# A change to a kernel

A Trainium2 kernel in raw Bass. Each change is traced through the code before it is run; then its result is given, and at the end why.

## The inputs

From the reference program:

~~~python
kernel_name = 'mk_xattn_ffn_d2_seqx_r4_e4d80d'
~~~

The reference program's inputs, by name, type and shape:

~~~text
x: float32 [2, 1024, 256]
ctx_768: float32 [2, 77, 192]
mask_BxS2_bk0: bool [2, 77]
L0_xattn_Wq: float32 [256, 256]
L0_xattn_bq: float32 [256]
L0_xattn_Wk: float32 [192, 256]
L0_xattn_bk: float32 [256]
L0_xattn_Wv: float32 [192, 256]
L0_xattn_bv: float32 [256]
L0_xattn_Wo: float32 [256, 256]
L0_xattn_bo: float32 [256]
L0_ffn_W1: float32 [1024, 256]
L0_ffn_b1: float32 [1024]
L0_ffn_W2: float32 [256, 1024]
L0_ffn_b2: float32 [256]
L1_xattn_ln_x_g: float32 [192]
L1_xattn_ln_x_b: float32 [192]
L1_xattn_ln_l_g: float32 [256]
L1_xattn_ln_l_b: float32 [256]
L1_xattn_qn_g: float32 [64]
L1_xattn_kn_g: float32 [64]
L1_xattn_Wq: float32 [256, 256]
L1_xattn_Wkv: float32 [512, 192]
L1_xattn_Wlkv: float32 [512, 256]
L1_xattn_Wo: float32 [256, 256]
L1_xattn_bo: float32 [256]
L1_ffn_gate_w: float32 [8, 256]
L1_ffn_gate_b: float32 [8]
L1_ffn_w1: float32 [8, 256, 1024]
L1_ffn_b1: float32 [8, 1024]
L1_ffn_w3: float32 [8, 256, 1024]
L1_ffn_b3: float32 [8, 1024]
L1_ffn_w2: float32 [8, 512, 256]
L1_ffn_b2: float32 [8, 256]
L1_ffn_sw1: float32 [256, 1024]
L1_ffn_sb1: float32 [1024]
L1_ffn_sw3: float32 [256, 1024]
L1_ffn_sb3: float32 [1024]
L1_ffn_sw2: float32 [512, 256]
L1_ffn_sb2: float32 [256]
~~~

## The kernel

This version passes the check below. Parts that the changes do not touch are left out, as marked.

~~~python
import concourse.bass as bass
from concourse import mybir
from contextlib import ExitStack
import numpy as np
_INS = ['x', 'ctx_768', 'mask_BxS2_bk0', 'L0_xattn_Wq', 'L0_xattn_bq', 'L0_xattn_Wk', 'L0_xattn_bk', 'L0_xattn_Wv',
        'L0_xattn_bv', 'L0_xattn_Wo', 'L0_xattn_bo', 'L0_ffn_W1', 'L0_ffn_b1', 'L0_ffn_W2', 'L0_ffn_b2',
        'L1_xattn_ln_x_g', 'L1_xattn_ln_x_b', 'L1_xattn_ln_l_g', 'L1_xattn_ln_l_b', 'L1_xattn_qn_g', 'L1_xattn_kn_g',
        'L1_xattn_Wq', 'L1_xattn_Wkv', 'L1_xattn_Wlkv', 'L1_xattn_Wo', 'L1_xattn_bo', 'L1_ffn_gate_w', 'L1_ffn_gate_b',
        'L1_ffn_w1', 'L1_ffn_b1', 'L1_ffn_w3', 'L1_ffn_b3', 'L1_ffn_w2', 'L1_ffn_b2', 'L1_ffn_sw1', 'L1_ffn_sb1',
        'L1_ffn_sw3', 'L1_ffn_sb3', 'L1_ffn_sw2', 'L1_ffn_sb2']
class Chain:
    def __init__(self, eng, sem):
        self.eng, self.sem, self.base, self.n, self.at, self.per = eng, sem, 0, 0, None, 0
    def loop(self, at, per):
        self.at, self.per, self.n = at, per, 0
    def done(self, turns):
        assert self.n == self.per, (self.n, self.per)
        self.base += turns * self.per
        self.at, self.n = None, 0
    def __call__(self, instruction):
        instruction.then_inc(self.sem, 1)
        self.n += 1
        if self.at is None:
            self.base, self.n = self.base + 1, 0
            self.eng.wait_ge(self.sem, self.base)
# ... lines 26 to 32 stand in the diff
    SK, DC = ins['ctx_768'].shape[1:]
    T = B * S // P
    TB = S // P
    KC = D // P
    SKB = B * SK
    HID = ins['L0_ffn_W1'].shape[0]
    HC = HID // P
    DH = ins['L1_xattn_qn_g'].shape[0]
    NH = D // DH
    QKV = 3 * D
    E = ins['L1_ffn_gate_w'].shape[0]
    I2 = ins['L1_ffn_w1'].shape[2]
    I = I2 // 2
    IC = I // P
# ... lines 47 to 49 left out
    DA = DH + 1
# ... lines 51 to 53 left out
    BIG = 1e30
    ALPHA, LIMIT = 1.702, 7.0
    WEXP = 2 * KC * I2 + IC * D
    OFF1, OFF3, OFF2 = 0, KC * I2, 2 * KC * I2
    SHARED = E
    SHARED_AT = E - 1
    NB = 2 * I2 + D
    ctx = ExitStack()
    with ctx:
        ctx.enter_context(nc.allow_non_contiguous_dma(reason="short bias columns"))
        def sb(name, shape, dt=f32):
            return ctx.enter_context(nc.sbuf_tensor(name, shape, dt))
        def sem(name):
            return ctx.enter_context(nc.semaphore(name))
        moe_in = nc.dram_tensor("moe_in", (SLOTS * P, D), f32, kind="Internal").ap()
        moe_x = nc.dram_tensor("moe_x", (T * P, D), f32, kind="Internal").ap()
# ... lines 70 to 75 stand in the diff
        class Words:
            def __init__(self, buf, at, end):
                self.buf, self.at, self.end = buf, at, end
            def take(self, n, parts=None, dt=None):
                a, words = self.at, n if dt is None else (n + 1) // 2
                self.at += words
                assert self.at <= self.end, (self.at, self.end)
                v = self.buf[:, a:a + words]
                if dt is not None:
                    v = v.bitcast(dt)
                return v if parts is None else v.rearrange("p (a b) -> p a b", a=parts)
        scr = Words(wexp, WEXP, SHARED_AT * WEXP)
        qkv = scr.take(T * QKV, T)
        mark = scr.at
        scr.at = WEXP
        w1_raw = scr.take(HC * D, HC)
        w2_raw = scr.take(KC * HID, KC)
        w1T = scr.take(KC * HID, KC, bf16)
        w2T = scr.take(HC * D, HC, bf16)
        b1_all = scr.take(HID)
        h_f = [scr.take(HID) for _ in range(2)]
        h_q = [scr.take(HID, dt=bf16) for _ in range(2)]
        h_qT = [scr.take(HID, HC, bf16) for _ in range(2)]
        assert scr.at <= mark
# ... lines 100 to 136 stand in the diff
        xq = [ax.take(D, dt=bf16) for _ in range(2)]
        xqT = [ax.take(D, KC, bf16) for _ in range(2)]
        p0 = ax.take(4 * SK, 4)
        ckv = ax.take(B * 2 * D, B)
        b2_all, bo1_all, gate_raw = ax.take(D), ax.take(D), ax.take(D)[0:E]
        ax.at = 0
        x_in = [ax.take(D) for _ in range(2)]
# ... lines 144 to 153 left out
        ident = sb("ident", [P, P])
        ident_b = sb("ident_b", [P, P], bf16)
        ones = sb("ones", [P, P])
        ones_b = sb("ones_b", [P, P], bf16)
        before = sb("before", [P, P], bf16)
        bias_b = sb("bias_b", [96, NB], bf16)
        hot_sh = sb("hot_sh", [96, P], bf16)
        sm = Words(small, 0, 800)
        stats = sm.take(T * 6, T)
        mv = sm.take((T + B) * 2, T + B)
        root_a, root_s, root_t, rstd = (sm.take(T * 2 * NH + 2 * NH) for _ in range(4))
# ... lines 165 to 167 left out
        gateb = sb("gateb", [P, E])
        cols = sm.take(40)
        bk0, bv0, bq0 = cols[:, 0:2], cols[:, 2:4], cols[:, 4:6]
        lg, lb, xg, xb = cols[:, 6:8], cols[:, 8:10], cols[:, 10:12], cols[:, 12:14]
        qg, kg = cols[:, 14:15], cols[:, 15:16]
        wsum, wsc, winv = cols[:, 16:18], cols[:, 18:20], cols[:, 20:22]
        amax, aden, arow = cols[:, 22:24], cols[:, 24:26], cols[:, 26:28]
# ... lines 175 to 189 stand in the diff
        score, biased, sel, cum, pos, row, tmp8 = (rt.take(T * E, T) for _ in range(7))
        big1, big2 = rt.take(T * E * E, T * E), rt.take(T * E * E, T * E)
        sel_b, cum_b, inc_b = (rt.take(T * E, T, bf16) for _ in range(3))
        lower = rt.take(E * E, E)
        cnt, cnt_i, ntile, tend, tstart = (rt.take(E) for _ in range(5))
# ... lines 195 to 202 left out
        slot_i = sb("slot_i", [1, SLOTS], i32)
        hot = sb("hot", [96, SLOTS], bf16)
        eno_i = sb("eno_i", [P, 1], i32)
        eno = sb("eno", [P, 1])
        names = """ld_x ld_l0 ld_ffn ld_l1 ld_route ld_shared ld_e0 ld_mid ld_last const prep_full prep_free
            root_in root_out chain chain_pool
# ... lines 209 to 215 stand in the diff
        s = {n: sem(n) for n in names}
        st_in = [sem(f"ym_in{u}") for u in range(2)]
        mnames = "xin xinT_full xinT prod lifted gated sigd lined hid hT_full hT y ysb hot yout".split()
        m = [{n: sem(f"m{k}_{n}") for n in mnames} for k in range(2)]
# ... lines 220 to 224 left out
        W = ins
# ... lines 226 to 231 left out
        def _(sp):
            def load(dst, src, to):
                sp.dma_start(dst, src).then_inc(s[to], 16)
                NLD[to] = NLD.get(to, 0) + 16
# ... lines 236 to 249 left out
            load(wq_raw[:], W['L1_xattn_Wq'].rearrange("(t p) n -> p t n", p=P), 'ld_l1')
            load(wlkv_raw[:], W['L1_xattn_Wlkv'].rearrange("(t p) n -> p t n", p=P), 'ld_l1')
            load(wkv_raw[:], W['L1_xattn_Wkv'].rearrange("(t p) n -> p t n", p=P), 'ld_l1')
            load(wo_raw[:], W['L1_xattn_Wo'].rearrange("(t p) n -> p t n", p=P), 'ld_l1')
            for dst, w in ((lg, 'L1_xattn_ln_l_g'), (lb, 'L1_xattn_ln_l_b')):
                load(dst, W[w].rearrange("(c p) -> p c", p=P), 'ld_l1')
            for dst, w in ((xg, 'L1_xattn_ln_x_g'), (xb, 'L1_xattn_ln_x_b')):
# ... lines 257 to 265 stand in the diff
            def expert(at, w1, w3, w2, to):
                base = at * WEXP
                for off, w, c in ((OFF1, w1, KC), (OFF3, w3, KC), (OFF2, w2, IC)):
                    n = w.shape[-1]
                    load(wexp[:, base + off:base + off + c * n].rearrange("p (c n) -> p c n", c=c),
                         w.rearrange("(c p) n -> p c n", p=P), to)
            expert(SHARED_AT, W['L1_ffn_sw1'], W['L1_ffn_sw3'], W['L1_ffn_sw2'], 'ld_shared')
            expert(0, W['L1_ffn_w1'][0], W['L1_ffn_w3'][0], W['L1_ffn_w2'][0], 'ld_e0')
            sp.wait_ge(s['const'], 1)
# ... lines 275 to 287 left out
            sp.wait_ge(s['a_oT'], 1)
# ... lines 289 to 296 left out
            def tiles(k, n, src, dst):
                def turn(t, u, first):
                    if not first:
                        sp.wait_ge(m[k]['xinT_full'], t - 1)
                    sp.dma_start(x_in[u], src[bass.ds(t * P, P), :]).then_inc(m_x[k][u], 16)
                def store(t, u):
                    sp.wait_ge(m[k]['ysb'], t + 1)
                    sp.dma_start(dst[bass.ds(t * P, P), :], y_sb[u]).then_inc(m_st[k][u], 16)
# ... lines 305 to 310 left out
                done = (n - 2) // 2 * 2
# ... lines 312 to 325 left out
            for t in range(T):
# ... lines 327 to 330 left out
                if t >= 1:
                    sp.wait_ge(c_used, t)
                    sp.dma_start(outv[:, t - 1, :], x_sb[:, t - 1, :]).then_inc(c_out, 16)
            sp.wait_ge(c_used, T)
            sp.dma_start(outv[:, T - 1, :], x_sb[:, T - 1, :]).then_inc(c_out, 16)
            sp.wait_ge(c_out, 16 * T)
        @block.gpsimd
        def _(pool):
            g = nc.gpsimd
            link = Chain(pool, s['chain_pool'])
            g.memset(zeros[:], 0.0).then_inc(s['const'], 1)
# ... lines 342 to 353 left out
            g.iota(eno_i[:], pattern=[[0, 1]], base=0, channel_multiplier=1).then_inc(s['const'], 1)
            with pool.Fori(0, T) as t:
                pool.wait_ge(s['f_xq'], t + 1)
                g.tensor_tensor(x_sb[:, bass.ds(t, 1), :].rearrange("p a d -> p (a d)"),
                                x_sb[:, bass.ds(t, 1), :].rearrange("p a d -> p (a d)"),
                                b2_all[:], ALU.add).then_inc(s['f_b2'], 1)
            with pool.Fori(0, T) as t:
                pool.wait_ge(s['l_xh'], t + 1)
                g.tensor_tensor(x_sb[:, bass.ds(t, 1), :].rearrange("p a d -> p (a d)"),
                                x_sb[:, bass.ds(t, 1), :].rearrange("p a d -> p (a d)"),
# ... lines 364 to 382 stand in the diff
                    pool.wait_ge(s['r_xT'], i * 2 + u)
                    g.tensor_copy(xn[:, u, :], xm[:, bass.ds(i * 2 + u, 1), :].rearrange("p a d -> p (a d)"))\
                        .then_inc(s['r_x'], 1)
            link(g.memset(lower[:], 1.0))
# ... lines 387 to 400 left out
            def pick(t, u):
                g.tensor_copy(hot_t[u][0:96, :], hot[:, bass.ds(t, 1)].to_broadcast([96, P])).then_inc(m[1]['hot'], 1)
# ... lines 403 to 422 left out
        def _(pe):
            mm = nc.tensor.matmul
            tr = nc.tensor.transpose
            unit = [0]
            def bank():
# ... lines 428 to 431 left out
            pe.wait_ge(s['const'], 2)
# ... lines 433 to 470 left out
            mm(o[:, 0:2], ones[:], wsum, start=True, stop=True).then_inc(s['prep_full'], 1)
# ... lines 472 to 485 left out
            pe.wait_ge(s['ld_l1'], NLD['ld_l1'])
# ... lines 487 to 526 left out
            G = 4
            with pe.Fori(0, B) as b:
                with pe.Fori(0, TB // G) as j:
                    it = b * (TB // G) + j
                    pe.wait_ge(s['g_xn'], it + 1)
# ... lines 532 to 535 left out
                    pe.wait_ge(s['g_xnT'], it + 1)
# ... lines 537 to 542 left out
                    pe.wait_ge(s['g_p'], it + 1)
# ... lines 544 to 546 left out
                    pe.wait_ge(s['g_pT'], it + 1)
# ... lines 548 to 604 left out
            with pe.Fori(0, (T - 4) // 2) as i:
                for u in range(2):
                    proj_in(i * 2 + (3 + u), 1 - u)
                    proj(i * 2 + (2 + u), u, False)
# ... lines 609 to 685 stand in the diff
                    pe.wait_ge(s['r_x'], t + 1)
                    for kc in range(KC):
                        last = tr(pb[u][:, kc * P:(kc + 1) * P], xn[:, u, kc * P:(kc + 1) * P], ident[:])
                    last.then_inc(s['r_xT_full'], 1)
                    pe.wait_ge(s['r_xT'], t + 1)
                    for kc in range(KC):
                        last = mm(pb[2][:, bass.ds(t * E, E)], xnT[:, kc, u * P:(u + 1) * P], gateT[:, kc, :],
# ... lines 693 to 699 stand in the diff
            def mixture(k, n, where, hot_of):
                def bring(t, u, turn):
                    pe.wait_ge(m_x[k][u], turn * 16 + 16)
                    pe.wait_ge(m[k]['xinT'], t)
                    for kc in range(KC):
                        last = tr(pb[4][:, kc * P:(kc + 1) * P], x_in[u][:, kc * P:(kc + 1) * P], ident[:])
# ... lines 706 to 719 left out
                def second(t, u, at):
# ... lines 721 to 724 left out
                    mm(pb[6][:, 0:D], hot_of(u), bias_b[:, 2 * I2:NB], start=False, stop=True).then_inc(m[k]['y'], 1)
                def step(t, u, turn, first, more):
                    at = where(t)
                    at_before = None if first else where(t, True)
                    pe.wait_ge(m[k]['xinT'], t + 1)
                    if k == 1:
                        pe.wait_ge(m[k]['hot'], t + 1)
                    pe.wait_ge(m[k]['gated'], t)
                    product(t, u, 0, at)
                    if not first:
                        hidden_T(t - 1)
                    pe.wait_ge(m[k]['lined'], t)
                    product(t, u, 1, at)
                    if not first:
                        second(t - 1, 1 - u, at_before)
                    if more:
                        bring(t + 1, 1 - u, turn)
# ... lines 742 to 762 left out
        def _(act):
# ... lines 764 to 770 left out
            with act.Fori(0, T // 4) as it:
                act.wait_ge(s['g_xnT_full'], it + 1)
                a(xnT[:, 0, :], pb[0][:], ACT.Copy)
                a(xnT[:, 1, :], pb[1][:], ACT.Copy).then_inc(s['g_xnT'], 1)
                act.wait_ge(s['g_sh'], it + 1)
# ... lines 776 to 778 left out
            def ffn_T(t, u):
                act.wait_ge(s['f_xqT_full'], t + 1)
                a(xqT[u][:].rearrange("p a b -> p (a b)"), pb[7][:].bitcast(bf16)[:, 0:D], ACT.Copy).then_inc(s['f_xqT'], 1)
# ... lines 782 to 784 left out
            def ffn_quant(t, u):
                act.wait_ge(s['f_hqT_full'], t + 1)
                a(h_qT[u][:].rearrange("p a b -> p (a b)"), pb[4 + u][:].bitcast(bf16), ACT.Copy).then_inc(s['f_hqT'], 1)
# ... lines 788 to 800 left out
            def proj_T(t, u, first):
# ... lines 802 to 804 left out
                for kc in range(KC):
                    last = a(xnT[:, kc, u * P:(u + 1) * P], pb[0][:, kc * P:(kc + 1) * P], ACT.Identity,
                             scale=lg[:, kc:kc + 1], bias=lb[:, kc:kc + 1])
                last.then_inc(s['l_xT'], 1)
            def proj_qk(t, u):
                act.wait_ge(s['l_qkv'], t + 1)
                act.wait_ge(s['const'], 2)
# ... lines 812 to 815 left out
            with act.Fori(0, (T - 2) // 2) as i:
                for u in range(2):
                    proj_qk(i * 2 + u, u)
                    proj_T(i * 2 + (2 + u), u, False)
# ... lines 820 to 853 stand in the diff
                    t = i * 2 + u
                    act.wait_ge(s['r_xT_full'], t + 1)
                    for kc in range(KC):
                        last = a(xnT[:, kc, u * P:(u + 1) * P], pb[u][:, kc * P:(kc + 1) * P], ACT.Copy)
                    last.then_inc(s['r_xT'], 1)
            act.wait_ge(s['r_e'], 1)
            a(score[:], score[:], ACT.Exp).then_inc(s['r_exp'], 1)
            def mixture(k, n):
                def tokens(t, u):
                    act.wait_ge(m[k]['xinT_full'], t + 1)
                    a(x_inT[u][:].rearrange("p a b -> p (a b)"), pb[4][:, 0:D], ACT.Copy).then_inc(m[k]['xinT'], 1)
                def lifted(t, side):
                    act.wait_ge(m[k]['prod'], t * 2 + (1 + side))
                    act.wait_ge(m[k]['lined' if side else 'gated'], t)
                    a(lift[side], pb[2 * side + 1][:], ACT.Copy).then_inc(m[k]['lifted'], 1)
                def hidden(t):
                    act.wait_ge(m[k]['hT_full'], t + 1)
                    a(h_moeT[:].rearrange("p a b -> p (a b)"), pb[5][:], ACT.Copy).then_inc(m[k]['hT'], 1)
                def result(t, u, turn):
                    act.wait_ge(m_st[k][u], turn * 16)
                    act.wait_ge(m[k]['y'], t + 1)
                    a(y_sb[u], pb[6][:, 0:D], ACT.Copy).then_inc(m[k]['ysb'], 1)
                def step(t, u, turn, first, more):
                    lifted(t, 0)
                    if not first:
                        hidden(t - 1)
                    act.wait_ge(m[k]['gated'], t + 1)
                    a(sig, gate, ACT.Sigmoid, scale=ALPHA).then_inc(m[k]['sigd'], 1)
                    lifted(t, 1)
                    if not first:
                        result(t - 1, 1 - u, turn)
                    if more:
                        tokens(t + 1, 1 - u)
# ... lines 887 to 899 left out
        def _(ve):
# ... lines 901 to 918 left out
            ve.wait_ge(s['const'], 2)
# ... lines 920 to 935 left out
            v.tensor_scalar(root_a[:, 0:T + B], mv[:, :, 1], LN_EPS, None, ALU.add).then_inc(s['root_in'], 1)
# ... lines 937 to 942 left out
            flat = lambda ap: ap.rearrange("p a b -> p (a b)")
# ... lines 944 to 960 left out
            v.tensor_reduce(wsum[:, 1:2], w2_raw[:], AX.XY, ALU.add, apply_absolute_value=True).then_inc(s['f_pre'], 1)
# ... lines 962 to 978 left out
            for kc in range(KC):
                o = filled()
                free(v.tensor_copy(wT[:, kc, D:QKV], o[:]))
            for kc, n in ((0, P), (1, DCR)):
                o = filled()
                free(v.tensor_copy(wcT[0:n, kc, :], o[0:n, :]))
            for hp in range(NH // 2):
                o = filled()
# ... lines 987 to 993 stand in the diff
            free(v.tensor_scalar(ctxT[0:DCR, 1, :], o[0:DCR, SKB:2 * SKB], xg[0:DCR, 1:2], xb[0:DCR, 1:2], ALU.mult, ALU.add))
            for b in range(B):
                o = filled()
                free(v.tensor_copy(ckv[0:SK, b, :], o[0:SK, :]))
            ve.wait_ge(s['prep_free'], units[0])
            def tile(t):
                return x_sb[:, bass.ds(t, 1), :].rearrange("p a d -> p (a d)")
            def col(ap, t):
# ... lines 1002 to 1007 left out
            with ve.Fori(0, T // 4) as it:
# ... lines 1009 to 1012 left out
                ve.wait_ge(s['g_sc'], it + 1)
                sc = pb[2][:, 0:4 * SK].rearrange("p (a b) -> p a b", a=4)
                link(v.tensor_reduce(mx4, sc, AX.X, ALU.max))
                v.tensor_tensor(p0[:], sc, mx4.unsqueeze(2).to_broadcast([P, 4, SK]), ALU.subtract).then_inc(s['g_sh'], 1)
                ve.wait_ge(s['g_p'], it + 1)
                link(v.tensor_reduce(sums4, p0[:], AX.X, ALU.add))
                link(v.reciprocal(sums4, sums4))
                ve.wait_ge(s['g_pT_full'], it + 1)
                v.tensor_copy(p0T[0:SK, :], pb[3][0:SK, :]).then_inc(s['g_pT'], 1)
                ve.wait_ge(s['g_av'], it + 1)
# ... lines 1023 to 1031 left out
            v.tensor_scalar(root_a[:, 0:T], mv[:, 0:T, 1], LN_EPS, None, ALU.add).then_inc(s['root_in'], 1)
            norm(T, 0.0)
            def ffn_quantise(t, u):
# ... lines 1035 to 1041 left out
                v.tensor_scalar(xq[u][:], xn[:, u, :], MAGIC, QB, ALU.subtract, ALU.min).then_inc(s['f_xq'], 1)
# ... lines 1043 to 1048 left out
            def ffn_requantise(t, u):
# ... lines 1050 to 1056 left out
                v.tensor_scalar(h_q[u], h_f[u], MAGIC, QB, ALU.subtract, ALU.min).then_inc(s['f_hq'], 1)
# ... lines 1058 to 1088 left out
            v.tensor_scalar(root_a[:, 0:T], root_t[:, 0:T], LN_EPS, None, ALU.add).then_inc(s['root_in'], 1)
# ... lines 1090 to 1094 left out
            def proj_kept(t, u):
                ve.wait_ge(s['l_qkv'], t + 1)
                v.tensor_copy(qkv[:, bass.ds(t, 1), 2 * D:QKV].rearrange("p a d -> p (a d)"), pb[2 + 2 * u][:, 0:D]).then_inc(s['l_v'], 1)
# ... lines 1098 to 1117 left out
            link.done((T - 2) // 2)
            proj_kept(T - 2, 0)
            proj_kept(T - 1, 1)
            link(v.tensor_copy(mx4[:, 0:1], hden[:, 0:1]))
            v.tensor_scalar(root_a[:, 0:NSS], ss_l[:, 0:NSS], 1.0 / DH, None, ALU.mult).then_inc(s['root_in'], 1)
# ... lines 1123 to 1164 stand in the diff
                link.loop(t, 1)
                link(statistics(t))
            link.done(T)
            aggregate()
            v.tensor_scalar(root_a[:, 0:T], mv[:, 0:T, 1], LN_EPS, None, ALU.add).then_inc(s['root_in'], 1)
            norm(T, 0.0)
            ve.wait_ge(s['zero'], 16 * SLOTS)
            with ve.Fori(0, T) as t:
                normalise(xm[:, bass.ds(t, 1), :].rearrange("p a d -> p (a d)"), t).then_inc(s['r_norm'], 1)
# ... lines 1174 to 1177 left out
            v.tensor_tensor(score[:], lg3, wide(den16), ALU.subtract).then_inc(s['r_e'], 1)
# ... lines 1179 to 1200 left out
            v.tensor_tensor(cum_b[:], cum[:], sel[:], ALU.subtract).then_inc(s['r_sel'], 1)
# ... lines 1202 to 1227 left out
            v.tensor_copy(hot_sh[:], eno[0:96, 0:1].to_broadcast([96, P])).then_inc(s['r_hot'], 1)
# ... lines 1229 to 1236 left out
            def mixture(k, n):
                def step(t):
                    ve.wait_ge(m[k]['lifted'], t * 2 + 1)
                    ve.wait_ge(m[k]['hid'], t)
                    link(v.tensor_tensor(gate, pb[0][:], lift[0], ALU.mult))
                    v.tensor_scalar(gate, gate, LIMIT, None, ALU.min).then_inc(m[k]['gated'], 1)
                    ve.wait_ge(m[k]['lifted'], t * 2 + 2)
                    link(v.tensor_tensor(line, pb[2][:], lift[1], ALU.mult))
                    v.tensor_scalar(line, line, LIMIT, -LIMIT, ALU.min, ALU.max).then_inc(m[k]['lined'], 1)
                    ve.wait_ge(m[k]['sigd'], t + 1)
                    link(v.tensor_tensor(sig, sig, gate, ALU.mult))
                    ve.wait_ge(m[k]['hT_full'], t)
                    v.scalar_tensor_tensor(h_moe, line, 1.0, sig, ALU.add, ALU.mult).then_inc(m[k]['hid'], 1)
# ... lines 1250 to 1255 left out
            for t in range(T):
# ... lines 1257 to 1261 left out
                v.tensor_tensor(x_sb[:, t, :], ya[u], ys[u], ALU.add).then_inc(c_used, 1)
# ... lines 1263 to 1277 left out
~~~

## The check

Each version is built for the chip and then run in the instruction-level simulator with its race detector on. The run must end, and the outputs must be finite and agree with the reference within bounds. A version can fail by a data race, a semaphore race, a deadlock, NaN or inf, wrong values, a read of memory that it has not written, or a refusal by the build. The simulator fills memory that was never written with NaN and refuses most reads of bytes that still belong to an earlier tile. The race detector takes semaphore waits and drains, with what follows from them, as order. Queue order serves between TensorE's matmuls and transposes, except in the row-tile case below; on another engine it does not order a compute instruction's write after an earlier compute instruction's read, whatever the distance. It also counts as data races, when nothing orders them, two engines on one PSUM bank and 32-partition quadrant, reads included; two matmuls from different row tiles of one tiling mode into one bank and quadrant; and two Pool instructions in which different Q7 cores both read or both write the same 16 partitions, the cores being counted from each operand's start partition. A wait on an engine's compute instruction covers its earlier compute instructions. Most reads of SBUF or PSUM bytes last written under another tensor's name are refused, padding included.

## Change 1, to the kernel above

~~~diff
--- before.py
+++ after.py
@@ -26,7 +26,7 @@
         else:
             self.eng.wait_ge(self.sem, self.at * self.per + (self.base + self.n))
 def program(nc, ins, out):
-    f32, bf16, i32 = mybir.dt.float32, mybir.dt.bfloat16, mybir.dt.int32
+    f32, bf16, i32, f32r = mybir.dt.float32, mybir.dt.bfloat16, mybir.dt.int32, mybir.dt.float32r
     ALU, ACT, AX = mybir.AluOpType, mybir.ActivationFunctionType, mybir.AxisListType
     P = 128
     B, S, D = ins['x'].shape
@@ -70,6 +70,16 @@
         moe_out = nc.dram_tensor("moe_out", (SLOTS * P, D), f32, kind="Internal").ap()
         moe_sh = nc.dram_tensor("moe_sh", (T * P, D), f32, kind="Internal").ap()
         x_sb = sb("x_sb", [P, T, D])
+        KW = -(-(S + SK) // 8) * 8
+        SPLIT = B * 4 * KW
+        early = ExitStack()
+        early.enter_context(nc.sbuf_tensor("early_rest", [P, SHARED_AT * WEXP - SPLIT], f32))
+        split = lambda name: [early.enter_context(nc.sbuf_tensor(f"{name}{u}", [P, KW], f32r)) for u in range(B)]
+        q_hi = split("q_hi")
+        q_lo = split("q_lo")
+        k_hl = split("k_hl")
+        k_hi = split("k_hi")
+        early.close()
         wexp = sb("wexp", [P, E * WEXP])
         aux = sb("aux", [P, 5250])
         small = sb("small", [P, 800])
@@ -100,37 +110,36 @@
         w1_t = h_f[0].bitcast(bf16).rearrange("p (a b) -> p a b", a=HC)
         w2_t = h_f[1].bitcast(bf16).rearrange("p (a b) -> p a b", a=KC)
         scr.at = mark
-        wT = scr.take(KC * QKV, KC)
-        wcT = scr.take(KC * 2 * D, KC)
         woT = scr.take(NH * (D + 1), NH)
         zeros = scr.take(D)
         mask_u = scr.take(SKB).bitcast(i32)
         first = scr.at
-        QT = [scr.take(S) for _ in range(2)]
-        KT = [scr.take(S + SK) for _ in range(2)]
-        vh = [scr.take((TB + 1) * DA, TB + 1) for _ in range(2)]
-        pT = [scr.take(512) for _ in range(3)]
-        oT = [scr.take(S) for _ in range(2)]
-        qs = [scr.take(TB * DH, TB) for _ in range(2)]
-        ks = [scr.take((TB + 1) * DH, TB + 1) for _ in range(2)]
-        ax = Words(wexp, first, scr.at)
-        l0_wq = ax.take(KC * D, KC)
-        l0_wk = ax.take(2 * D, 2)
-        l0_wv = ax.take(2 * D, 2)
-        l0_wo = ax.take(KC * D, KC)
-        l0_wqT = ax.take(KC * D, KC)
-        ctx_sb = ax.take(B * DC, B)
-        ctxT = ax.take(2 * SKB, 2)
-        kT0 = ax.take(KC * SKB, KC)
-        vT0 = ax.take(KC * SKB, KC)
-        m0 = ax.take(KC * SKB, KC)
-        c0 = ax.take(SKB)
-        vv0 = ax.take(B * D, B)
-        bo0 = ax.take(D)
+        wT = scr.take(KC * QKV, KC)
+        wcT = scr.take(KC * 2 * D, KC)
+        l0_wq = scr.take(KC * D, KC)
+        l0_wk = scr.take(2 * D, 2)
+        l0_wv = scr.take(2 * D, 2)
+        l0_wo = scr.take(KC * D, KC)
+        l0_wqT = scr.take(KC * D, KC)
+        ctx_sb = scr.take(B * DC, B)
+        ctxT = scr.take(2 * SKB, 2)
+        kT0 = scr.take(KC * SKB, KC)
+        vT0 = scr.take(KC * SKB, KC)
+        m0 = scr.take(KC * SKB, KC)
+        c0 = scr.take(SKB)
+        vv0 = scr.take(B * D, B)
+        bo0 = scr.take(D)
         wq_raw = scr.take(KC * D, KC)
         wlkv_raw = scr.take(2 * KC * D, 2 * KC)
         wkv_raw = scr.take(2 * KC * DC, 2 * KC)
         wo_raw = scr.take(KC * D, KC)
+        scr.at = first
+        q_dup = scr.take(TB * P, TB)
+        k_dup = scr.take((TB + 1) * P, TB + 1)
+        vh = [scr.take((TB + 1) * DA, TB + 1) for _ in range(2)]
+        pT = [scr.take(512) for _ in range(3)]
+        oT = [scr.take(S) for _ in range(2)]
+        assert scr.at <= SHARED_AT * WEXP - SPLIT
         ax = Words(aux, 0, 5250)
         xn = ax.take(4 * D, 4)
         xnT = ax.take(KC * 512, KC)
@@ -175,15 +184,14 @@
         hmax, hden, hrow = cols[:, 28:30], cols[:, 30:32], cols[:, 32:34]
         yden = cols[:, 34:36]
         maskc_u = sb("maskc_u", [SK, B], i32)
-        mask_row = sb("mask_row", [P, B, SK])
+        mask_row = sb("mask_row", [1, SKB], bf16)
         mask_col = sb("mask_col", [SK, B])
-        mask_now = sb("mask_now", [SK, 1])
         mx4, sums4 = sm.take(4), sm.take(4)
-        mx3 = sm.take(TB * 3, TB)
+        mx8 = sm.take(TB)
         negm = sm.take(TB)
         p0T = xnT[:, 0, :]
-        cmask = p0[:, 0, :]
-        pb = [ctx.enter_context(nc.psum_tensor(f"bank{n}", [P, 512], f32)) for n in range(8)]
+        banks = ctx.enter_context(nc.psum_tensor("banks", [P, 8 * 512], f32))
+        pb = [banks[:, n * 512:(n + 1) * 512] for n in range(8)]
         rt = Words(wexp, SHARED_AT * WEXP - 7200, SHARED_AT * WEXP)
         NORM_AT = 4
         xm = wexp[:, NORM_AT * WEXP:NORM_AT * WEXP + T * D].rearrange("p (a b) -> p a b", a=T)
@@ -209,7 +217,7 @@
             g_xn g_xnT_full g_xnT g_sc g_sh g_p g_pT_full g_pT g_av
             f_xq f_xqT_full f_xqT f_acc f_pre f_h f_amax f_h127 f_hq f_hqT_full f_hqT f_y f_yout f_b2
             l_xh l_xT_full l_xT l_qkv l_qk l_v l_sq l_ss l_bo
-            a_qk a_v t_full t_free a_mx_full a_mx_free a_negm a_rows a_s_full a_p a_pv a_o a_oT
+            a_qk a_v a_hi a_khi t_full t_free a_mx_full a_mx_free a_negm a_s_full a_p a_pv a_o a_oT
             r_norm r_x r_xT_full r_xT r_logit r_e r_exp r_sel r_pos r_done r_slot r_hot r_bias
             zero xdram scat
             """.split()
@@ -257,9 +265,10 @@
                 load(dst[:, 0:1], W[w][0:P].rearrange("(p a) -> p a", a=1), 'ld_l1')
                 load(dst[0:DCR, 1:2], W[w][P:DC].rearrange("(p a) -> p a", a=1), 'ld_l1')
             for dst, w in ((qg, 'L1_xattn_qn_g'), (kg, 'L1_xattn_kn_g')):
-                load(dst[0:DH], W[w].rearrange("(p a) -> p a", a=1), 'ld_l1')
+                for r in range(0, P, DH):
+                    load(dst[r:r + DH], W[w].rearrange("(p a) -> p a", a=1), 'ld_l1')
             load(bo1_all[:], W['L1_xattn_bo'].partition_broadcast(P), 'ld_l1')
-            load(mask_u, W['mask_BxS2_bk0'].rearrange("b k -> (b k)").partition_broadcast(P), 'ld_l1')
+            load(mask_u[0:1, :], W['mask_BxS2_bk0'].rearrange("b k -> (b k)").rearrange("(a n) -> a n", a=1), 'ld_l1')
             load(maskc_u[:], W['mask_BxS2_bk0'].rearrange("b k -> k b"), 'ld_l1')
             load(gate_raw[:], W['L1_ffn_gate_w'], 'ld_l1')
             load(gateb[:], W['L1_ffn_gate_b'].partition_broadcast(P), 'ld_l1')
@@ -364,19 +373,22 @@
                                 bo1_all[:], ALU.add).then_inc(s['l_bo'], 1)
             pool.wait_ge(s['l_bo'], T)
             for u in range(2):
-                link(g.memset(KT[u][DH:DA, :], 1.0))
+                link(g.memset(k_hl[u][:, S + SK:KW].bitcast(f32), 0.0))
+                link(g.memset(k_hi[u][DH:DA, 0:S + SK].bitcast(f32), 1.0))
                 link(g.memset(vh[u][:, :, DH:DA], 1.0))
-            with pool.Fori(0, B) as b:
-                with pool.Fori(0, NH // 2) as hp:
-                    it = b * (NH // 2) + hp
-                    for u in range(2):
-                        pool.wait_ge(s['a_o'], it * 2)
-                        col = hp * (2 * DH) + (2 * D + u * DH)
-                        g.tensor_copy(vh[u][:, 0:TB, 0:DH], qkv[:, bass.ds(b * TB, TB), bass.ds(col, DH)])
-                        colc = hp * (2 * DH) + (D + u * DH)
-                        g.tensor_copy(vh[u][0:SK, TB, 0:DH],
-                                      ckv[0:SK, bass.ds(b, 1), bass.ds(colc, DH)].rearrange("p a d -> p (a d)"))\
-                            .then_inc(s['a_v'], 1)
+            def head(n, h, b):
+                if n is not None:
+                    pool.wait_ge(s['a_o'], n - 1)
+                pool.wait_ge(s['a_hi'], 5 if n is None and b == 0 else 10 if n is None else n * 5 + 5)
+                col = h * DH + 2 * D
+                g.tensor_copy(vh[b][:, 0:TB, 0:DH], qkv[:, b * TB:(b + 1) * TB, bass.ds(col, DH)])
+                g.tensor_copy(vh[b][0:SK, TB, 0:DH], ckv[0:SK, b, bass.ds(h * DH + D, DH)]).then_inc(s['a_v'], 1)
+                g.tensor_copy(k_hi[b][0:DH, 0:S + SK], k_hl[b][0:DH, 0:S + SK]).then_inc(s['a_khi'], 1)
+            head(None, 0, 0)
+            head(None, 0, 1)
+            with pool.Fori(0, NH - 1) as i:
+                for b in range(B):
+                    head(i * 2 + (2 + b), i + 1, b)
             pool.wait_ge(s['r_norm'], T)
             with pool.Fori(0, T // 2) as i:
                 for u in range(2):
@@ -609,77 +621,100 @@
             proj_in(T - 1, 1)
             proj(T - 2, 0, False)
             proj(T - 1, 1, False)
-            USES = 15
             TP = pb[7]
             KTILES = [(c * P, P) for c in range(TB)] + [(S, SK)]
-            with pe.Fori(0, B) as b:
-                with pe.Fori(0, NH // 2) as hp:
-                    it = b * (NH // 2) + hp
-                    for u in range(2):
-                        n = it * 2 + u
-                        use = [0]
-                        def claim():
-                            pe.wait_ge(s['t_free'], n * USES + use[0])
-                            use[0] += 1
-                        pe.wait_ge(s['a_qk'], n + 1)
-                        for half in range(2):
-                            claim()
-                            for j in range(4):
-                                last = mm(TP[0:DH, j * P:(j + 1) * P], qs[u][:, half * 4 + j, :], ident[:], start=True, stop=True)
-                            last.then_inc(s['t_full'], 1)
-                        for half in range(2):
-                            claim()
-                            for j in range(4):
-                                last = mm(TP[0:DH, j * P:(j + 1) * P], ks[u][:, half * 4 + j, :], ident[:], start=True, stop=True)
-                            last.then_inc(s['t_full'], 1)
-                        claim()
-                        mm(TP[0:DH, 0:SK], ks[u][0:SK, TB, :], ident[0:SK, 0:SK], start=True, stop=True).then_inc(s['t_full'], 1)
-                        pe.wait_ge(s['t_free'], n * USES + 5)
-                        for t in range(TB):
-                            for k, (a, w) in enumerate(((0, 512), (512, 512), (S, SK))):
-                                if t == 0:
-                                    pe.wait_ge(s['a_mx_free'], n * (3 * TB))
-                                else:
-                                    pe.wait_ge(s['a_mx_free'], n * (3 * TB) + (3 * t - 2 + k))
-                                mm(pb[k][:, 0:w], QT[u][0:DH, t * P:(t + 1) * P], KT[u][0:DH, a:a + w], start=True, stop=True)\
-                                    .then_inc(s['a_mx_full'], 1)
-                        pe.wait_ge(s['a_negm'], n + 1)
-                        for half in range(2):
-                            claim()
-                            for j in range(4):
-                                t = half * 4 + j
-                                last = mm(TP[DH:DA, j * P:(j + 1) * P], negm[:, t:t + 1], ident[:], start=True, stop=True)
-                            last.then_inc(s['t_full'], 1)
-                        pe.wait_ge(s['t_free'], n * USES + 7)
-                        pe.wait_ge(s['a_v'], n + 1)
-                        NU = 2 * len(KTILES)
-                        def scores(q):
-                            c, half = divmod(q, 2)
-                            a, w = KTILES[c]
-                            if q >= 2:
-                                pe.wait_ge(s['a_p'], n * NU + (q - 1))
-                            mm(pb[3 + q % 2][0:w, :], KT[u][0:DA, a:a + w], QT[u][0:DA, half * 512:(half + 1) * 512],
-                               start=True, stop=True).then_inc(s['a_s_full'], 1)
-                        def values(q):
-                            c, half = divmod(q, 2)
-                            a, w = KTILES[c]
-                            pe.wait_ge(s['a_p'], n * NU + (q + 1))
-                            mm(pb[5 + half][0:DA, :], vh[u][0:w, c, :], pT[q % 3][0:w, :], start=c == 0,
-                               stop=c == len(KTILES) - 1).then_inc(s['a_pv'], 1)
-                        scores(0)
-                        for q in range(NU):
-                            if q + 1 < NU:
-                                scores(q + 1)
-                            if q == 0:
-                                pe.wait_ge(s['a_o'], n)
-                            values(q)
-                        pe.wait_ge(s['a_o'], n + 1)
-                        for t in range(TB):
-                            claim()
-                            mm(TP[:, 0:D + 1], oT[u][0:DA, t * P:(t + 1) * P],
-                               woT[0:DA, bass.ds(hp * 2 + u, 1), :].rearrange("p a d -> p (a d)"), start=True, stop=True)\
-                                .then_inc(s['t_full'], 1)
-                        assert use[0] == USES
+            NU = 2 * len(KTILES)
+            flat = lambda v: v.rearrange("p a b -> p (a b)")
+            def claim(use):
+                if not isinstance(use, int) or use > 0:
+                    pe.wait_ge(s['t_free'], use)
+            def turned(n, use, b, k):
+                if k == 0:
+                    pe.wait_ge(s['a_qk'], n + 1)
+                claim(use + k)
+                if k < 4:
+                    src = q_dup if k < 2 else k_dup
+                    for j in range(4):
+                        last = tr(TP[:, j * P:(j + 1) * P], src[:, (k % 2) * 4 + j, :], ident[:])
+                else:
+                    last = tr(TP[:, 0:SK], k_dup[0:SK, TB, :], ident[0:SK, 0:SK])
+                last.then_inc(s['t_full'], 1)
+            def maxima(n, use, b, t):
+                if t == 0:
+                    pe.wait_ge(s['t_free'], use + 5)
+                if t > 0 or not isinstance(n, int) or n > 0:
+                    pe.wait_ge(s['a_mx_free'], n * TB + t)
+                for a, w in ((0, 512), (512, 512), (S, SK + SK % 2)):
+                    mm(banks[:, a:a + w], q_hi[b][:, t * P:(t + 1) * P], k_hl[b][:, a:a + w], start=True, stop=a < S)
+                mm(banks[:, S:S + SK], ones_b[0:1, :], mask_row[0:1, b * SK:(b + 1) * SK], start=False, stop=True)\
+                    .then_inc(s['a_mx_full'], 1)
+            def minus(n, use, half):
+                if half == 0:
+                    pe.wait_ge(s['a_negm'], n + 1)
+                claim(use + half)
+                for j in range(4):
+                    last = mm(TP[DH:DA, j * P:(j + 1) * P], negm[:, half * 4 + j:half * 4 + j + 1], ident[:], start=True, stop=True)
+                last.then_inc(s['t_full'], 1)
+            def scores(n, b, q):
+                c, half = divmod(q, 2)
+                a, w = KTILES[c]
+                if q >= 2 or not isinstance(n, int) or n > 0:
+                    pe.wait_ge(s['a_p'], n * NU + (q - 1))
+                cols = slice(half * 512, (half + 1) * 512)
+                mm(pb[3 + q % 2][0:w, :], k_hl[b][:, a:a + w], q_hi[b][:, cols], start=True, stop=False)
+                mm(pb[3 + q % 2][0:w, :], k_hi[b][0:DA, a:a + w], q_lo[b][0:DA, cols], start=False, stop=True)\
+                    .then_inc(s['a_s_full'], 1)
+            def values(n, b, q):
+                c, half = divmod(q, 2)
+                a, w = KTILES[c]
+                pe.wait_ge(s['a_p'], n * NU + (q + 1))
+                mm(pb[5 + half][0:DA, :], vh[b][0:w, c, :], pT[q % 3][0:w, :], start=c == 0,
+                   stop=c == len(KTILES) - 1).then_inc(s['a_pv'], 1)
+            def joined(n, h, use, b, t):
+                if t == 0:
+                    pe.wait_ge(s['a_o'], n + 1)
+                claim(use + t)
+                mm(TP[:, 0:D + 1], oT[b][0:DA, t * P:(t + 1) * P], flat(woT[0:DA, bass.ds(h, 1), :]), start=True, stop=True)\
+                    .then_inc(s['t_full'], 1)
+            def step(n, b, h_last, use, first, last):
+                pe.wait_ge(s['t_free'], use)
+                pe.wait_ge(s['a_khi'], n + 1)
+                pe.wait_ge(s['a_v'], n + 1)
+                out_at = use if last else use + 5
+                minus_at = use + 5 if first else use + 5 + TB
+                scores(n, b, 0)
+                for q in range(NU):
+                    if q + 1 < NU:
+                        scores(n, b, q + 1)
+                    if q == 0 and not first:
+                        pe.wait_ge(s['a_o'], n)
+                    values(n, b, q)
+                    if q < 5 and not last:
+                        turned(n + 1, use, 1 - b, q)
+                    if 5 <= q < 5 + TB:
+                        if not last:
+                            maxima(n + 1, use, 1 - b, q - 5)
+                        if not first:
+                            joined(n - 1, h_last, out_at, 1 - b, q - 5)
+                    if q in (15, 16) and not last:
+                        minus(n + 1, minus_at, q - 15)
+            HEADS = B * NH
+            USES = 5 + TB + 2
+            for k in range(5):
+                turned(0, 0, 0, k)
+            pe.wait_ge(s['a_v'], 1)
+            for t in range(TB):
+                maxima(0, 0, 0, t)
+            for half in range(2):
+                minus(0, 5, half)
+            step(0, 0, 0, 7, True, False)
+            with pe.Fori(0, NH - 1) as i:
+                step(i * 2 + 1, 1, i, i * (2 * USES) + (USES - 1), False, False)
+                step(i * 2 + 2, 0, i, i * (2 * USES) + (2 * USES - 1), False, False)
+            end = (HEADS - 1) * USES - 1
+            step(HEADS - 1, 1, NH - 1, end, False, True)
+            for t in range(TB):
+                joined(HEADS - 1, NH - 1, end + TB, 1, t)
             with pe.Fori(0, T // 2) as i:
                 for u in range(2):
                     t = i * 2 + u
@@ -693,7 +728,6 @@
                                   start=kc == 0, stop=kc == KC - 1)
                     last.then_inc(s['r_logit'], 1)
             pe.wait_ge(s['r_sel'], 1)
-            flat = lambda v: v.rearrange("p a b -> p (a b)")
             mm(pb[0][:, 0:T * E], before[:], flat(sel_b), start=True, stop=False)
             mm(pb[0][:, 0:T * E], ones_b[:], flat(cum_b), start=False, stop=True)
             mm(pb[1][:, 0:E], ones_b[:], inc_b[:, T - 1, :], start=True, stop=True).then_inc(s['r_pos'], 1)
@@ -820,34 +854,43 @@
             proj_qk(T - 2, 0)
             proj_qk(T - 1, 1)
             root(T * 2 * NH + 2 * NH)
-            USES, NU = 15, 2 * (TB + 1)
-            with act.Fori(0, B) as b:
-                with act.Fori(0, NH // 2) as hp:
-                    it = b * (NH // 2) + hp
-                    for u in range(2):
-                        n = it * 2 + u
-                        dsts = [(QT[u][0:DH, 0:512], qg), (QT[u][0:DH, 512:S], qg), (KT[u][0:DH, 0:512], kg),
-                                (KT[u][0:DH, 512:S], kg), (KT[u][0:DH, S:S + SK], kg)]
-                        for k, (dst, gam) in enumerate(dsts):
-                            act.wait_ge(s['t_full'], n * USES + (k + 1))
-                            a(dst, pb[7][0:DH, 0:dst.shape[-1]], ACT.Copy, scale=gam[0:DH, :]).then_inc(s['t_free'], 1)
-                        for half in range(2):
-                            act.wait_ge(s['t_full'], n * USES + (6 + half))
-                            a(QT[u][DH:DA, half * 512:(half + 1) * 512], pb[7][DH:DA, :], ACT.Copy).then_inc(s['t_free'], 1)
-                        for q in range(NU):
-                            act.wait_ge(s['a_s_full'], n * NU + (q + 1))
-                            if q >= 3:
-                                act.wait_ge(s['a_pv'], n * NU + (q - 2))
-                            else:
-                                act.wait_ge(s['a_pv'], n * NU)
-                            if q < 2 * TB:
-                                a(pT[q % 3], pb[3 + q % 2][:], ACT.Exp).then_inc(s['a_p'], 1)
-                            else:
-                                a(pT[q % 3][0:SK, :], pb[3 + q % 2][0:SK, :], ACT.Exp, bias=mask_now[:])\
-                                    .then_inc(s['a_p'], 1)
-                        act.wait_ge(s['a_pv'], n * NU + NU)
-                        a(oT[u][0:DA, 0:512], pb[5][0:DA, :], ACT.Copy)
-                        a(oT[u][0:DA, 512:S], pb[6][0:DA, :], ACT.Copy).then_inc(s['a_o'], 1)
+            NU = 2 * (TB + 1)
+            HEADS, USES = B * NH, 5 + TB + 2
+            def high(n, use, b, k):
+                act.wait_ge(s['t_full'], use + (k + 1))
+                act.wait_ge(s['const'], 2)
+                dst, gam = ((q_hi[b][:, (k % 2) * 512:(k % 2 + 1) * 512], qg) if k < 2 else
+                            (k_hl[b][:, (k - 2) * 512:min((k - 1) * 512, S + SK)], kg))
+                a(dst, pb[7][:, 0:dst.shape[-1]], ACT.Copy, scale=gam[:, :]).then_inc(s['a_hi'], 1)
+            def minus(use, b, half):
+                act.wait_ge(s['t_full'], use + (half + 1))
+                a(q_lo[b][DH:DA, half * 512:(half + 1) * 512], pb[7][DH:DA, :], ACT.Copy).then_inc(s['t_free'], 1)
+            def step(n, b, use, first, last):
+                minus_at = use + 5 if first else use + 5 + TB
+                for q in range(NU):
+                    act.wait_ge(s['a_s_full'], n * NU + (q + 1))
+                    if q >= 3 or not first:
+                        act.wait_ge(s['a_pv'], n * NU + (q - 2))
+                    if q < 2 * TB:
+                        a(pT[q % 3], pb[3 + q % 2][:], ACT.Exp).then_inc(s['a_p'], 1)
+                    else:
+                        a(pT[q % 3][0:SK, :], pb[3 + q % 2][0:SK, :], ACT.Exp, bias=mask_col[:, b:b + 1]).then_inc(s['a_p'], 1)
+                    if 1 <= q <= 5 and not last:
+                        high(n + 1, use, 1 - b, q - 1)
+                    if q in (16, 17) and not last:
+                        minus(minus_at, 1 - b, q - 16)
+                act.wait_ge(s['a_pv'], n * NU + NU)
+                a(oT[b][0:DA, 0:512], pb[5][0:DA, :], ACT.Copy)
+                a(oT[b][0:DA, 512:S], pb[6][0:DA, :], ACT.Copy).then_inc(s['a_o'], 1)
+            for k in range(5):
+                high(0, 0, 0, k)
+            for half in range(2):
+                minus(5, 0, half)
+            step(0, 0, 7, True, False)
+            with act.Fori(0, NH - 1) as i:
+                step(i * 2 + 1, 1, i * (2 * USES) + (USES - 1), False, False)
+                step(i * 2 + 2, 0, i * (2 * USES) + (2 * USES - 1), False, False)
+            step(HEADS - 1, 1, (HEADS - 1) * USES - 1, False, True)
             root(T)
             with act.Fori(0, T // 2) as i:
                 for u in range(2):
@@ -987,7 +1030,7 @@
                 free(v.tensor_copy(woT[0:DH, 2 * hp:2 * hp + 2, 0:D], o[0:DH, :].rearrange("p (a b) -> p a b", a=2)))
             o = filled()
             free(v.tensor_copy(flat(gateT[:]), o[:, 0:KC * E]))
-            v.tensor_scalar(flat(mask_row[:]), mask_u, BIG, -BIG, ALU.mult, ALU.add)
+            v.tensor_scalar(mask_row[:], mask_u[0:1, :], BIG, -BIG, ALU.mult, ALU.add)
             v.tensor_scalar(mask_col[:], maskc_u[:], BIG, -BIG, ALU.mult, ALU.add).then_inc(s['f_pre'], 1)
             o = filled()
             v.tensor_scalar(ctxT[:, 0, :], o[:, 0:SKB], xg[:, 0:1], xb[:, 0:1], ALU.mult, ALU.add)
@@ -1123,42 +1166,72 @@
             norm(NSS, RMS_EPS)
             rq = rstd[:, 0:T * 2 * NH].rearrange("p (a b) -> p a b", a=T)
             link(v.tensor_scalar(rq[:, :, 0:NH], rq[:, :, 0:NH], float(DH) ** -0.5, None, ALU.mult))
-            USES = 15
+            HEADS, USES = B * NH, 5 + TB + 2
             ve.wait_ge(s['l_bo'], T)
-            with ve.Fori(0, B) as b:
-                with ve.Fori(0, NH // 2) as hp:
-                    it = b * (NH // 2) + hp
-                    link.loop(it, 2 * (TB + 1 + TB))
-                    for u in range(2):
-                        n = it * 2 + u
-                        h = hp * 2 + u
-                        for dst, a0, r0 in ((qs[u][:], 0, 0), (ks[u][:, 0:TB, :], D, NH)):
-                            src = qkv[:, bass.ds(b * TB, TB), bass.ds(hp * (2 * DH) + (a0 + u * DH), DH)]
-                            r = rq[:, bass.ds(b * TB, TB), bass.ds(hp * 2 + (r0 + u), 1)]
-                            v.tensor_tensor(dst, src, r.to_broadcast([P, TB, DH]), ALU.mult)
-                        v.tensor_copy(mask_now[:], mask_col[:, bass.ds(b, 1)])
-                        rc = rstd[0:SK, bass.ds(b * NH + hp * 2 + (T * 2 * NH + u), 1)]
-                        csrc = ckv[0:SK, bass.ds(b, 1), bass.ds(hp * (2 * DH) + u * DH, DH)].rearrange("p a d -> p (a d)")
-                        v.tensor_scalar(ks[u][0:SK, TB, :], csrc, rc, None, ALU.mult).then_inc(s['a_qk'], 1)
-                        for t in range(TB):
-                            for k in range(2):
-                                ve.wait_ge(s['a_mx_full'], n * (3 * TB) + (3 * t + k + 1))
-                                v.tensor_reduce(mx3[:, t, k:k + 1], pb[k][:], AX.X, ALU.max).then_inc(s['a_mx_free'], 1)
-                            ve.wait_ge(s['a_mx_full'], n * (3 * TB) + (3 * t + 3))
-                            v.tensor_tensor(cmask, pb[2][:, 0:SK], mask_row[:, bass.ds(b, 1), :].rearrange("p a d -> p (a d)"), ALU.add)\
-                                .then_inc(s['a_mx_free'], 1)
-                            ve.wait_ge(s['a_mx_free'], n * (3 * TB) + (3 * t + 3))
-                            link(v.tensor_reduce(mx3[:, t, 2:3], cmask, AX.X, ALU.max))
-                        v.tensor_reduce(negm, mx3[:], AX.X, ALU.max, negate=True).then_inc(s['a_negm'], 1)
-                        for t in range(TB):
-                            ve.wait_ge(s['t_full'], n * USES + (8 + t))
-                            link(v.reciprocal(yden[:, 0:1], pb[7][:, D:D + 1]))
-                            row_t = b * TB + t
-                            v.scalar_tensor_tensor(tile(row_t), pb[7][:, 0:D], yden[:, 0:1], tile(row_t), ALU.mult, ALU.add)\
-                                .then_inc(s['t_free'], 1)
-                        ve.wait_ge(s['t_free'], n * USES + USES)
-                        link(v.tensor_copy(yden[:, 1:2], yden[:, 0:1]))
-            link.done(B * NH // 2)
+            def scaled(h, b):
+                for dst, a0, r0 in ((q_dup, 0, 0), (k_dup[:, 0:TB, :], D, NH)):
+                    src = qkv[:, b * TB:(b + 1) * TB, bass.ds(h * DH + a0, DH)].unsqueeze(2).to_broadcast([P, TB, 2, DH])
+                    r = rq[:, b * TB:(b + 1) * TB, bass.ds(h + r0, 1)].unsqueeze(2).to_broadcast([P, TB, 2, DH])
+                    v.tensor_tensor(dst.rearrange("p t (a d) -> p t a d", a=2), src, r, ALU.mult)
+                rc = rstd[0:SK, bass.ds(h + (b * NH + T * 2 * NH), 1)]
+                csrc = ckv[0:SK, b, bass.ds(h * DH, DH)].unsqueeze(1).to_broadcast([SK, 2, DH])
+                v.tensor_scalar(k_dup[0:SK, TB, :].rearrange("p (a d) -> p a d", a=2), csrc, rc, None, ALU.mult)\
+                    .then_inc(s['a_qk'], 1)
+            def low(n, b, k):
+                ve.wait_ge(s['a_hi'], n * 5 + (k + 1))
+                if k < 2:
+                    hi, dst, src, gam = q_hi[b][0:DH], q_lo[b][0:DH], pb[7][0:DH], qg[0:DH, :]
+                else:
+                    hi, dst, src, gam = k_hl[b][DH:P], k_hl[b][DH:P], pb[7][DH:P], kg[DH:P, :]
+                at = slice((k % 2) * 512, (k % 2 + 1) * 512) if k < 4 else slice(S, S + SK)
+                v.scalar_tensor_tensor(dst[:, at], src[:, 0:at.stop - at.start], gam, hi[:, at].bitcast(f32), ALU.mult, ALU.subtract)\
+                    .then_inc(s['t_free'], 1)
+            def maximum(n, t):
+                ve.wait_ge(s['a_mx_full'], n * TB + (t + 1))
+                v.tensor_reduce(mx8[:, t:t + 1], banks[:, 0:S + SK], AX.X, ALU.max).then_inc(s['a_mx_free'], 1)
+            def minus(n):
+                ve.wait_ge(s['a_mx_free'], n * TB + TB)
+                v.tensor_scalar(negm, mx8, -1.0, None, ALU.mult).then_inc(s['a_negm'], 1)
+            def joined(use, b, t):
+                ve.wait_ge(s['t_full'], use + (t + 1))
+                link(v.reciprocal(yden[:, 0:1], pb[7][:, D:D + 1]))
+                x_t = x_sb[:, b * TB + t, :]
+                v.scalar_tensor_tensor(x_t, pb[7][:, 0:D], yden[:, 0:1], x_t, ALU.mult, ALU.add).then_inc(s['t_free'], 1)
+            def step(n, b, use, h_next, first, last, more):
+                if not last:
+                    for k in range(5):
+                        low(n + 1, 1 - b, k)
+                for t in range(TB):
+                    if not last:
+                        maximum(n + 1, t)
+                    if not first:
+                        joined(use if last else use + 5, 1 - b, t)
+                if not last:
+                    minus(n + 1)
+                if more:
+                    scaled(h_next, b)
+            scaled(0, 0)
+            for k in range(5):
+                low(0, 0, k)
+            ve.wait_ge(s['t_free'], 5)
+            scaled(0, 1)
+            for t in range(TB):
+                maximum(0, t)
+            minus(0)
+            step(0, 0, 7, 1, True, False, True)
+            with ve.Fori(0, NH - 2) as i:
+                link.loop(i, 2 * TB)
+                step(i * 2 + 1, 1, i * (2 * USES) + (USES - 1), i + 1, False, False, True)
+                step(i * 2 + 2, 0, i * (2 * USES) + (2 * USES - 1), i + 2, False, False, True)
+            link.done(NH - 2)
+            end = (HEADS - 3) * USES - 1
+            step(HEADS - 3, 1, end, NH - 1, False, False, True)
+            step(HEADS - 2, 0, end + USES, None, False, False, False)
+            end += 2 * USES
+            step(HEADS - 1, 1, end, None, False, True, False)
+            for t in range(TB):
+                joined(end + TB, 1, t)
+            ve.wait_ge(s['t_free'], end + 2 * TB)
             v.tensor_copy(mx4[:, 0:1], yden[:, 0:1]).then_inc(s['a_oT'], 1)
             ve.wait_ge(s['a_oT'], 1)
             with ve.Fori(0, T) as t:
~~~

### Trace

1. The hunks, in order.
   - `f32r` is named.
   - `early` allocates `early_rest` and eight `[P, KW]` f32r tensors, closes, and `wexp` then takes the same bytes.
   - The scratch order changes: `wT`, `wcT` and the `l0_*` buffers come after `first`; `q_dup`, `k_dup`, `vh`, `pT`, `oT` restart at `first`.
   - `mask_row` becomes `[1, SKB]` bf16; `mask_now`, `cmask`, `mx3` go; `mx8` arrives; PSUM becomes one tensor `banks`.
   - Semaphores `a_hi`, `a_khi` are added and `a_rows` goes; `qg`, `kg` are loaded twice down the partitions; `mask_u` fills only row 0.
   - Pool, PE, ACT and DVE attention loops are rewritten as a pipeline over heads n, with b = n % 2.

2. Bytes of the early tensors. `SPLIT = B*4*KW`, and for B=2 four pairs of KW words fill it exactly. KW is a multiple of 8 words, so no 32-byte padding shifts them. They end at word `SHARED_AT*WEXP`, before the shared expert. The assertion keeps `oT` below them. Does anything read them under the wrong name? `q_hi`, `q_lo`, `k_hl`, `k_hi` are written and read by those names. Later `rt` and expert loads write as `wexp` before their own use, as far as printed. Raw weights that may lie there were consumed during preparation.

3. Reuse at `first`. `q_dup` and `k_dup` cover `wT`, which `proj` reads. DVE writes them only after `proj_kept(T - 1, 1)`, which waits `l_qkv` at T, so PE has read `wT`. Pool's `vh` memset waits only `l_bo` at T. With D=256, `q_dup` and `k_dup` take (8+9)*128 = 2176 words, past `wT`'s 1536, so `vh` meets `wcT` and layer-0 buffers only. Those were last read before `prep_free` or in layer 0. This closes.

4. The odd tail. With S=1024 and, for example, SK=77, KW=1104 and `maxima` moves 78 columns, 1024 to 1101. Who writes column 1101? Pool's `memset(k_hl[u][:, S + SK:KW]...)`, for both u before the first head. PE waits `a_v` at 1 before `maxima(0...)`, and that increment follows the linked memsets. The reduce reads only `0:S + SK`. The mask matmul continues the bank-2 group with `start=False`, each output inside one bank. `ones_b` is covered by the same Pool wait if Pool made it; its writing line is left out.

5. Bank 7 counts. Start: turned 0..4, minus 5 and 6, then `step(0, ...)` with use 7. It claims 7..11 and minus at 12, 13, leaving 14. The first loop step has use `USES - 1` = 14: turned 14..18, joined 19..26, minus 27, 28, leaving 29. The second uses 29. For NH=4, trip i=2 uses 74 and 89, leaving 104, equal to `(HEADS - 1) * USES - 1`. The last step joins at 104..111, and the tail at 112..119; DVE ends waiting on 120. DVE's peeled steps use 74, 89, 104. All agree. Both ACT and DVE increment `t_free`; can a wait be met by the wrong one? Each use begins only after the previous increment, so the order is fixed.

6. Deadlock, middle head. PE at q=0: scores(0), scores(1), wait `a_o` n, values(0), turned(0). ACT at q=1 does exp(1), then high(0), whose `t_full` was just given. DVE low(0) frees use+1, which PE's turned(1) needs. At q=5, `maxima` waits use+5, from low(4) after high(4), which ACT does after exp(5); scores(5) went out at q=4. At q=12 the last maximum and joined go out, so `a_negm` arrives before q=15. ACT runs exp(16) before minus, and PE needs exp(16) for values(16) before minus half 1. No cycle appears.

7. Single `q_dup`/`k_dup`: does `scaled` overwrite them while PE reads? In step n, DVE has passed low(n+1, 4), which waits `a_hi`, itself after the fifth `t_full`. `scaled` for n+2 follows. The heads passed are i+1 with b=1 and i+2 with b=0, right for n+2.

8. Double buffers. `high(n+1)` writes `q_hi[1-b]`, `k_hl[1-b]`, last read by head n-1; its `t_full` comes from PE after that step. Pool's copy from `k_hl` is protected too: PE waited `a_khi` n+1 before turning n+1. Pool's write to `vh`, `k_hi` for n waits `a_o` n-1, so head n-2 is finished. `pT` slots repeat every 3 and NU=18: for q=0, `a_pv` at 18n-2 is the previous head's q=15, the right reader. Banks 3 and 4: `a_p` at 18n-1 for q=0 is exp(16), again right.

9. DVE neighbours. `yden` is rewritten by the next reciprocal after the previous `scalar_tensor_tensor` reads it; the next `t_full` depends on PE claiming that `t_free`, so it is ordered. `mx8` is rewritten only after a PE `a_mx_full` issued after PE saw `a_negm`. The loop has 2*TB = 16 links per trip, as `link.loop(i, 2 * TB)` says. `k_hl[DH:P]` is updated in place within one instruction, after ACT's write.

10. Values. `k_hl` holds high over low, `q_hi` the high part twice; the second product adds `k_hi`·`q_lo` and row DH adds ones times minus the maximum. Rounding that row shifts all keys of a query alike, and the denominator cancels it. The low×low term alone is dropped. The mask enters maxima as 0 or about -1e30, and the exponent through `mask_col[:, b:b + 1]`.

11. Legality. `low` has one PSUM tensor input, and its SBUF operands start together at 0 or 64. The reduce over three banks is a read; the Trainium skill says one instruction may read several PSUM banks. Pool touches only SBUF. The mask matmul has K=1 beside K=128 matmuls, different tiling modes. The f32 memsets into bytes later read as f32r write exact values 0 and 1; the Trainium skill does not say whether the build demands f32r there. SBUF use falls.

12. Forecast: no ordering fault stands. The riskiest new access is bank 7, shared by PE, ACT and DVE; the `claim` waits on `t_free`, with the waits on `t_full` and `a_hi`, close it. The remaining doubt is an f32r build rule. A pass is expected.

Verdict before the run: it passes the check (chance of passing: 77 in 100).

### Result

The version passed the check.

## Why change 1 passed

A near version failed with a data race:

~~~text
RaceCondition: Single-core race (core 0)
READ(k_hl0) without proper synchronization with prior op WRITE(k_hl0) which is Pool instruction #50, but this READ is only synchronized with Pool instructions through #49.
Prior Instruction I-415 :  PL Memset wait:S[l_bo]>=16 out=[dt.float32@k_hl0_set+1101:[[1104, 128], [1, 3]]] mode=Const constant=0  update:S[chain_pool]++1
Current Instruction I-1228 :  PE Matmult out=[dt.float32@banks_set+1024:[[4096, 128], [1, 78]]] in=[dt.float32r@k_hl0_set+1024:[[1104, 128], [1, 78]], dt.float32r@q_hi0_set:[[1104, 128], [1, 128]]] start_tensor_calc=True stop_tensor_calc=False tile_size=(128, 128) tile_position=(0, 0) 
~~~

From that version to this one:

~~~diff
--- before.py
+++ after.py
@@ -380,9 +380,8 @@
                 if n is not None:
                     pool.wait_ge(s['a_o'], n - 1)
+                pool.wait_ge(s['a_hi'], 5 if n is None and b == 0 else 10 if n is None else n * 5 + 5)
                 col = h * DH + 2 * D
                 g.tensor_copy(vh[b][:, 0:TB, 0:DH], qkv[:, b * TB:(b + 1) * TB, bass.ds(col, DH)])
                 g.tensor_copy(vh[b][0:SK, TB, 0:DH], ckv[0:SK, b, bass.ds(h * DH + D, DH)]).then_inc(s['a_v'], 1)
-                pool.wait_ge(s['a_hi'], 5 if n is None and b == 0 else 10 if n is None else n * 5 + 5)
-                pool.wait_ge(s['const'], 2)
                 g.tensor_copy(k_hi[b][0:DH, 0:S + SK], k_hl[b][0:DH, 0:S + SK]).then_inc(s['a_khi'], 1)
             head(None, 0, 0)
@@ -704,4 +703,5 @@
             for k in range(5):
                 turned(0, 0, 0, k)
+            pe.wait_ge(s['a_v'], 1)
             for t in range(TB):
                 maxima(0, 0, 0, t)
~~~

The near version broke at the odd context tail. In the message the product starts at word 1024 of `k_hl0`, which is S, and the memset at word 1101, which is S + SK, so SK is 77. `maxima` reads `SK + SK % 2` = 78 columns of `k_hl`, words 1024 to 1101. ACT and DVE fill only words 0 to 1100. Word 1101 comes only from Pool's `link(g.memset(k_hl[u][:, S + SK:KW].bitcast(f32), 0.0))`.

The near version had no PE wait that covers that memset before the maxima of head 0. Its message names the pair: Pool instruction #50, the Memset I-415, and the Matmult I-1228, which was synchronised with Pool only through #49. The waits on `a_qk` and `t_free` order DVE and ACT work, not this Pool write.

The passing version adds `pe.wait_ge(s['a_v'], 1)` before `maxima(0, 0, 0, t)`. The increment on `a_v` stands on a Pool copy in `head(None, 0, 0)`, issued after the memsets for both u. By the check's rule, a wait on an engine's compute instruction covers its earlier compute instructions, so `k_hl[1]` is covered too. The other lines that differ move Pool's `a_hi` wait ahead of the `vh` copies and drop its `const` wait; they add no wait of PE on the memset, and the message does not speak of them.

In the near version the extra product lands in a column that the reduce over `0:S + SK` does not read. Harm to the outputs is therefore doubtful (not run on a chip).

The trace in hindsight. The forecast was right. Step 4 decided it: it asked who writes column 1101, found the Pool memset and closed it with the `a_v` wait, which is exactly the near version's race. The recount agrees: uses 14, 29, 74, 89 and 104, the final wait on 120, 16 links per trip, and `a_pv` at 18n-2 and `a_p` at 18n-1 for q = 0.

Step 2's reuse "as far as printed", step 3's last reads in preparation and layer 0, and step 4's writer of `ones_b` rested on left-out lines. Step 11's tiling modes were partly a guess. The pass settles for this checker the doubt about f32 memsets into bytes read as f32r, and the reuse under new names; it settles nothing about the chip.

To carry over. When a matmul's width is rounded up to an even count, find who writes the extra column and which wait of the reading engine covers that writer before the first read, not only the writers of the real columns.
